# A change to a kernel

A Trainium2 kernel in raw Bass. Each change is traced through the code before it is run; then its result is given, and at the end why.

## The inputs

From the reference program:

~~~python
kernel_name = 'mk_adj_preln_d2_adj_128_b20718'
_drawn_inputs = setup_inputs
def setup_inputs(seed: int = 0):
    np.random.seed(seed)
    _w = jnp.asarray
    def _rec_inputs():
        import jax
        import jax.numpy as jnp
        _gk = jax.random.key(seed)
        x = -0.0005207 + 1.001 * jax.random.normal(jax.random.fold_in(_gk, 1), (8192, 128), jnp.float32)
        _a = jax.random.bernoulli(jax.random.fold_in(_gk, 2), 0.000488281, (8192, 8192))
        _a = jnp.logical_or(_a, jnp.swapaxes(_a, -1, -2))
        _a = jnp.logical_or(_a, jnp.eye(8192, dtype=bool))
        _af = _a.astype(jnp.float32)
        adj = _af
        return x, adj
    x, adj = _rec_inputs()
    def _L0_gnn_setup():
        import jax, jax.numpy as jnp
        import numpy as np
        N = 16384
        U = 128
        AVG_DEGREE = 32
        key = jax.random.key(seed)
        kx, ka, kw = jax.random.split(key, 3)
        x = jax.random.normal(kx, (N, U), dtype=jnp.float32)
        adj = (jax.random.uniform(ka, (N, N)) < AVG_DEGREE / N).astype(jnp.float32)
        W = jax.random.normal(kw, (U, U), dtype=jnp.float32) * 0.05
        b = jnp.zeros((U,), dtype=jnp.float32)
        return {'x': x, 'adj': adj, 'W': W, 'b': b}
    _L0_gnn_all = _L0_gnn_setup()
    _L0_gnn_in = {k: v for k, v in _L0_gnn_all.items() if k in ('W', 'b', )}
    del _L0_gnn_all
    def _L1_gnn_setup():
        import jax, jax.numpy as jnp
        import numpy as np
        N = 8192
        D_IN = 128
        D_OUT = 128
        key = jax.random.key(seed)
        k1, k2, k3, k4 = jax.random.split(key, 4)
        x = jax.random.normal(k1, (N, D_IN), dtype=jnp.float32)
        adj = jax.random.uniform(k2, (N, N), dtype=jnp.float32)
        W = jax.random.normal(k3, (D_OUT, D_IN), dtype=jnp.float32) * (1.0 / np.sqrt(D_IN))
        b = jax.random.normal(k4, (D_OUT,), dtype=jnp.float32) * 0.01
        return {'x': x, 'adj': adj, 'W': W, 'b': b}
    _L1_gnn_all = _L1_gnn_setup()
    _L1_gnn_in = {k: v for k, v in _L1_gnn_all.items() if k in ('W', 'b', )}
    del _L1_gnn_all
    return {
        "x": x,
        "adj": adj,
        "L0_gnn_W": _L0_gnn_in["W"],
        "L0_gnn_b": _L0_gnn_in["b"],
        "L1_gnn_W": _L1_gnn_in["W"],
        "L1_gnn_b": _L1_gnn_in["b"],
    }
def setup_inputs(seed=0):
    import zlib
    import numpy as np
    out = dict(_drawn_inputs(seed))
    spreads = {'L0_gnn_b': (0.0, 0.1)}
    factors = {'L1_gnn_b': 25.821}
    for name, (base, spread) in spreads.items():
        noise = np.random.default_rng([zlib.crc32(name.encode()), seed]).standard_normal(out[name].shape)
        drawn = base * np.exp(spread * noise) if base else spread * noise
        out[name] = jnp.asarray(drawn.astype(out[name].dtype))
    for name, factor in factors.items():
        out[name] = (out[name] * factor).astype(out[name].dtype)
    return out
~~~

## The kernel

This version passes the check below. Parts that the changes do not touch are left out, as marked.

~~~python
import math
import numpy as np
import concourse.bass as bass
from concourse import mybir
from contextlib import ExitStack
F32 = mybir.dt.float32
I32 = mybir.dt.int32
ALU = mybir.AluOpType
ACT = mybir.ActivationFunctionType
AX = mybir.AxisListType
F16 = mybir.dt.float16
E4 = mybir.dt.float8e4
E5 = mybir.dt.float8e5
U8 = mybir.dt.uint8
U32 = mybir.dt.uint32
U16 = mybir.dt.uint16
P = 128
N = 8192
D = 128
NB = N // P
CW = 512
CB = CW // P
NC = N // CW
TB = 4
TC = NB // TB
RING = 4
EPS = 1e-5
MAGIC = float(0x5F3759DF)
HUGE = 3e38
UB = 2 * TB
UC = NB // UB
WORDS = CW // 4
GB = 2
GC = UC // GB
GT = GB * UB // TB
MARK_RING = 8
TILE = TB * CW
MARK = 16.0
MARK_WORD = 0x10101010
MARK_BIT = 4
ONE_LOG = 5
ONE = 2.0 ** -ONE_LOG
LO = 64.0
H_SCALE = 4096.0
BIT = {0: 3, 4: 2, 2: 1, 6: 0, 1: 7, 5: 6, 3: 5, 7: 4}
NORM_PARTS = [16, 16, 16, 16]
H_PART = 8
SUM_BOUND = 93000.0
KEPT = 3
KEPT_AFTER = (4, 5, 5, 6, 7, 7, 8, 9, 9, 10, 11, 11)
COUNT_STEPS = 11
FEATURE_STEPS = 18
ACT_MARKED = [0, 1, 2, 3, 4, 5, 7, 9, 11, 13] + [TC + i for i in range(1, TC, 2)] + [g for g in range(2 * TC, 5 * TC) if g % 4 == 3]
AHEAD = {2 * TC + 7: (13, 14), 2 * TC + 11: (11, 12), 3 * TC + 7: (9, 10), 3 * TC + 11: (7, 8)}
AHEAD_COLUMNS = [c for pair in AHEAD.values() for c in pair]
FIRST_AHEAD = min(AHEAD_COLUMNS)
LATE = list(range(TC)) + ACT_MARKED[10:] + [c * TC + i for c in sorted(AHEAD_COLUMNS) for i in range(2)]
LATE_STEP = 4
H_BEFORE = {1: (0, 1), 2: (2,), 6: (3,), 8: (4,), 10: (5,), 12: (6,), 14: (7,)}
class Entry:
    def __init__(self, at, g, ahead=False):
        self.at, self.g, self.ahead = at, g, ahead
        self.c, self.i = g // TC, g % TC
        self.hole = not ahead and self.c in AHEAD_COLUMNS and self.i < 2
# ... lines 65 to 72 left out
ORDER = entries()
LOADED = [e for e in ORDER if not e.hole]
LOAD_AT = {e.g: a for a, e in enumerate(LOADED)}
OWN = {e.g: e.at for e in ORDER if not e.ahead}
GROUPS = len(ORDER) // 4
def units_of(r):
    return range(1 if ORDER[4 * r].hole else 0, 2)
def groups_upto(c):
    return OWN[c * TC + TC - 1] // 4 + 1
def marked_upto(at):
    return sum(e.g not in ACT_MARKED and not e.hole for e in ORDER[:at + 1])
def act_marked_upto(at):
    return sum(e.g in ACT_MARKED and not e.hole for e in ORDER[:at + 1])
def signed_upto(at):
    return sum(e.g not in LATE and not e.hole for e in ORDER[:at + 1])
def multiplied_upto(at):
    return sum(not e.hole for e in ORDER[:at + 1])
SIGNED = signed_upto(len(ORDER) - 1)
OWN_BEFORE = {e.at: max(h for h in AHEAD if OWN[h] < e.at) for e in ORDER if e.ahead}
AHEAD_AT = {e.c: e.at for e in ORDER if e.ahead and e.i == 0}
AHEAD_IN = {c: g // TC for g, pair in AHEAD.items() for c in pair}
SAVED_BY = {now + 1: 2 * sum(g < (now + 1) * TC for g in AHEAD) for now in sorted({g // TC for g in AHEAD})}
FINISH = {"sums out": 2, "project": 4, "bias": 7, "scale": 8, "sigmoid": 8, "gate": 10, "high": 11, "low": 14}
FINISH_FIRST = {"sums out": 1, "project": 3, "bias": 5, "scale": 6, "sigmoid": 5, "gate": 7, "high": 7, "low": None}
def finish_at(what, e):
    if e.ahead:
        return what == "low" and e.at == OWN[2 * TC + 7] + 2
    return e.c >= 1 and e.i == (FINISH_FIRST if e.c == 2 else FINISH)[what]
KEPT_UNPACK_AFTER = 3
COUNT_AFTER = (2, 3, 5, 6, 7, 9, 11, 11, 11, 13, 15)
COUNT_OUT_AFTER = 15
EARLY_OUT_LAG = 2
SECOND_ORDER = (3, 0, 4, 1, 5, 2, 6, 15, 7, 14, 8, 13, 9, 12, 10, 11)
THIRD_UNITS = ((0, 1), (2, 3), (6, 7), (4, 5))
PART_SLOTS = 8
def second_pieces(n):
    if n < KEPT:
        return [((UC - 1,), False)]
    first = n - 1
    units = list(range(first // 2, UC))
    return [(tuple(units[a:a + 2]), a == 0 and first % 2 == 1) for a in range(0, len(units), 2)]
class Piece:
    def __init__(self, step, n, units, half):
        self.step, self.n, self.units, self.half = step, n, units, half
    def blocks(self):
        for g, u in enumerate(self.units):
            for k in range(TB if self.half and g == 0 else 0, UB):
                yield u * UB + k, g, k
PIECES = [Piece(k, n, units, half) for k, n in enumerate(SECOND_ORDER) for units, half in second_pieces(n)]
PIECES += [Piece(NC + n, n, units, False) for n in range(NC) for units in THIRD_UNITS]
FIRST_PIECE = [min(m for m, piece in enumerate(PIECES) if piece.step == k) for k in range(2 * NC)] + [len(PIECES)]
PART_RANK = {n: r for r, n in enumerate(n for n in SECOND_ORDER if n >= KEPT)}
def project_blocks():
    sizes = [sum(len(list(piece.blocks())) for piece in PIECES if piece.step == k) for k in range(2 * NC)]
    at = [6]
    for k in range(1, 2 * NC):
        at.append(min(max(6, PROJECT_GAP - (sizes[k - 1] - at[k - 1])), sizes[k] - 2))
    return at
# ... lines 131 to 137 left out
PROJECT_GAP = 28
PROJECT_BLOCK = project_blocks()
MADE_AT = {n: k for k, n in enumerate(SECOND_ORDER)}
def chain(dve, step, start):
    count = [start]
    def link(ins):
        ins.then_inc(step, 1)
        count[0] = count[0] + 1
        dve.wait_ge(step, count[0])
    return link
RSQRT_STEPS = 11
SCALE_STEPS = 5 + RSQRT_STEPS
def rsqrt(nc, link, v, r, a):
    link(nc.vector.tensor_scalar(r.bitcast(I32), v.bitcast(I32), 1, None, ALU.logical_shift_right))
    link(nc.vector.tensor_scalar(r.bitcast(I32), r.bitcast(I32), -1.0, MAGIC, ALU.mult, ALU.add))
    for _ in range(3):
        link(nc.vector.scalar_tensor_tensor(a, r, -0.5, r, ALU.mult, ALU.mult))
        link(nc.vector.tensor_tensor(a, a, v, ALU.mult))
        link(nc.vector.scalar_tensor_tensor(r, a, 1.5, r, ALU.add, ALU.mult))
def norm_scales(nc, link, stats, total, var, rstd, tmp):
    st = stats.rearrange("p (j s) -> p j s", s=6)
    tot = total.rearrange("p (j s) -> p j s", s=2)
# ... lines 160 to 162 left out
    link(nc.vector.scalar_tensor_tensor(var, tot[:, :, 1], 1.0 / D, tmp, ALU.mult, ALU.add))
    link(nc.vector.tensor_scalar(var, var, EPS, None, ALU.add))
    rsqrt(nc, link, var, rstd, tmp)
class GeneralSignals:
    def __init__(self, sem):
        self.x_in = [sem(f"g_x_in{q}") for q in range(4)]
        self.tile_in = [sem(f"g_tile_in{s}") for s in range(RING)]
        self.tile_mm, self.tile_red, self.degstep = sem("g_tile_mm"), sem("g_tile_red"), sem("g_degstep")
        self.degacc_done, self.own_ready = sem("g_degacc_done"), sem("g_own_ready")
        self.nT_ready, self.z_done, self.zb_ready = sem("g_nT_ready"), sem("g_z_done"), sem("g_zb_ready")
        self.sig_ready, self.node_ready, self.gated = sem("g_sig_ready"), sem("g_node_ready"), sem("g_gated")
        self.xch_in = [sem("g_xch_in0"), sem("g_xch_in1")]
        self.xn_ready = sem("g_xn_ready")
        self.xn_out = [sem("g_xn_out0"), sem("g_xn_out1")]
        self.stat_done, self.scale_step, self.rs_done = sem("g_stat_done"), sem("g_scale_step"), sem("g_rs_done")
        self.stats_ready, self.xb_ready, self.out_ready = sem("g_stats_ready"), sem("g_xb_ready"), sem("g_out_ready")
        self.out_done = [sem("g_out_done0"), sem("g_out_done1")]
        self.neigh_done, self.ln_stat, self.ln_step = sem("g_neigh_done"), sem("g_ln_stat"), sem("g_ln_step")
        self.ln_ready, self.h_ready, self.deg_done = sem("g_ln_ready"), sem("g_h_ready"), sem("g_deg_done")
        self.dcol_done, self.dinv_step = sem("g_dcol_done"), sem("g_dinv_step")
def program(nc, x, adj, w0, b0, w1t, b1, out):
# ... lines 184 to 187 left out
    with ctx:
        def sb(name, shape, dt=F32):
            return ctx.enter_context(nc.sbuf_tensor(name, shape, dt))
        def pb(name):
            return ctx.enter_context(nc.psum_tensor(name, [P, CW], F32))
        def sem(name):
            return ctx.enter_context(nc.semaphore(name))
        xn_dram = nc.dram_tensor("xn_scratch", [P, NB * D], F32, kind="Internal").ap()
        part_dram = nc.dram_tensor("part_scratch", [(NC - KEPT) * P, CW], F32, kind="Internal").ap()
# ... lines 197 to 205 left out
        w_sb = sb("w_sb", [P, 2 * D])
        b_sb = sb("b_sb", [P, 2 * D])
        ident = sb("ident", [P, P])
        ident8 = sb("ident8", [P, P], E4)
        ones = sb("ones", [P, P])
# ... lines 211 to 213 left out
        stats = sb("stats", [P, NB * 6])
        mv = sb("mv", [P, NB * 2])
        var = sb("var", [P, NB])
        rstd = sb("rstd", [P, NB])
        tmp = sb("tmp", [P, NB])
        nmr = sb("nmr", [P, NB])
# ... lines 220 to 226 left out
        flag_f = sb("flag_f", [P, 1])
        flag = sb("flag", [P, 1], I32)
        s_row = sb("s_row", [P, D])
        alpha = sb("alpha", [P, 1])
        nT = sb("nT", [P, 2 * CW])
        stage = sb("stage", [P, CW])
        zb = sb("zb", [P, CW])
# ... lines 234 to 240 left out
        wsq, bound, wtmp = stage[:, 0:D], stage[:, D:2 * D], stage[:, 2 * D:3 * D]
# ... lines 242 to 246 left out
        kept_ps = [pb(f"kept{n}_ps") for n in range(KEPT)]
        z_ps = pb("z_ps")
        misc_ps = pb("misc_ps")
        deg_ps, differ_ps, scol_ps, wsum_ps = misc_ps[:, 0:CB], misc_ps[:, CB:CB + 1], misc_ps[:, 8:9], misc_ps[:, D:2 * D]
        G = GeneralSignals(sem)
        x_in = [sem(f"x_in{u}") for u in range(len(NORM_PARTS))]
        w_in, w1_in = sem("w_in"), sem("w1_in")
        act_marked, late_in, late_counted, late_ones = sem("act_marked"), [sem("late_in0"), sem("late_in1")], sem("late_counted"), sem("late_ones")
        tile_in = [sem(f"tile_in{s}") for s in range(RING)]
        ones_set, ident_zero, ident_set, ident8_set, row_zero = (
            sem("ones_set"), sem("ident_zero"), sem("ident_set"), sem("ident8_set"), sem("row_zero"))
        ln_stat, ln_step, ln_ready = sem("ln_stat"), sem("ln_step"), sem("ln_ready")
        hy_ready, hhi_ready, h_ready = sem("hy_ready"), sem("hhi_ready"), sem("h_ready")
        marked, counted, tile_mm = sem("marked"), sem("counted"), sem("tile_mm")
        pack4_ready, pack2_ready, bits_ready = sem("pack4_ready"), sem("pack2_ready"), sem("bits_ready")
        count_step, counted16, dcol_done, deg_done = sem("count_step"), sem("counted16"), sem("dcol_done"), sem("deg_done")
        wsq_ready, wsum_done, bound_step, s_ready, s_col_done, alpha_copied, alpha_ready = (
            sem("wsq_ready"), sem("wsum_done"), sem("bound_step"), sem("s_ready"), sem("s_col_done"), sem("alpha_copied"),
            sem("alpha_ready"))
        nT_ready, z_done, zb_ready, sig_ready = sem("nT_ready"), sem("z_done"), sem("zb_ready"), sem("sig_ready")
# ... lines 267 to 283 left out
        def blocks(buf, first, n):
            return buf[:, bass.ds(first * D, n * D)]
        def hi_of(node, j, n=1):
            return node[:, j * D:(j + n) * D]
        def lo_of(node, j, n=1):
            return node[:, (NB + j) * D:(NB + j + n) * D]
        def b3(ap):
            return ap.rearrange("p (j d) -> p j d", d=D)
        def bias(which):
            return b_sb[:, which * D:(which + 1) * D].unsqueeze(1).to_broadcast([P, CB, D])
        def half(buf, par):
            return buf[:, par * CW:(par + 1) * CW]
        def slot(i):
            return ring[:, (i % RING) * TILE:(i % RING + 1) * TILE]
        def loaded_slot(g):
            return slot(LOAD_AT[g])
        def tile_arrived(eng, g):
            eng.wait_ge(tile_in[LOAD_AT[g] % RING], 16 * (LOAD_AT[g] // RING + 1))
        def mark_tile(at):
            return marks[:, (at % MARK_RING) * TILE:(at % MARK_RING + 1) * TILE]
        def halves(buf):
            return buf[:, :].rearrange("p (h n) -> p h n", h=2)
        def saved_x(c):
            return bits[:, (c * UC + UC + UC // 2) * WORDS:(c * UC + UC + UC // 2) * WORDS + CW].bitcast(F32)
        def saved_y(c):
            return node_b[:, :].rearrange("p (h n) -> p h n", h=2)[:, :, c * CB * D // 2:(c + 1) * CB * D // 2]
        def part_slot(n):
            q = PART_RANK[n] % PART_SLOTS
            return parts_in[:, q * CW:(q + 1) * CW]
        def late_slot(e):
            return parts_in[:, (e % 2) * TILE:(e % 2 + 1) * TILE]
        def unpack_bit(dst, src, k):
            shift = ALU.logical_shift_left if BIT[k] < MARK_BIT else ALU.logical_shift_right
            return nc.vector.tensor_scalar(dst, src, abs(MARK_BIT - BIT[k]), MARK_WORD, shift, ALU.bitwise_and)
        def branch(eng, fast, general):
            eng.wait_ge(flag_ready, 1)
            found = eng.value_load(flag[0:1, 0:1], min_val=0, max_val=1)
            with eng.If(found == 0):
                fast()
            with eng.Else():
                for par in range(2):
                    eng.wait_ge(out_done[par], 16 * NC // 2)
                general()
        def chunks(eng, body):
            body(0, 0)
            with eng.Fori(1, NC // 2) as turn:
                body(turn, 1)
# ... lines 331 to 333 left out
            def load_x(a, n, arrived):
                sp.dma_start(b3(node_b[:, a * D:(a + n) * D]), x_v[:, a:a + n, :]).then_inc(arrived, 16)
            def load_tile(g):
                sp.dma_start(loaded_slot(g), adj_t[g, :, :]).then_inc(tile_in[LOAD_AT[g] % RING], 16)
# ... lines 338 to 364 left out
            def load_node(n):
                sp.dma_start(b3(half(xch, n % 2)), xn_v[:, n * CB:(n + 1) * CB, :]).then_inc(xch_in[n % 2], 16)
# ... lines 367 to 397 left out
            branch(sp, lambda: sp.wait_ge(flag_ready, 1), general)
        @block.gpsimd
        def _(pool):
            nc.gpsimd.memset(ident[:, :], 0.0).then_inc(ident_zero, 1)
            pool.wait_ge(ident_zero, 1)
            nc.gpsimd.affine_select(out=ident[:, :], in_=ident[:, :], compare_op=ALU.not_equal, fill=1.0, base=0,
                                    pattern=[[-1, P]], channel_multiplier=1).then_inc(ident_set, 1)
            for part in range(NB // H_PART):
                pool.wait_ge(hy_ready, part + 1)
                nc.gpsimd.tensor_scalar(hi_of(node_a16, part * H_PART, H_PART), blocks(node_b, part * H_PART, H_PART),
                                        1.0, 1.0, ALU.mult, ALU.mult).then_inc(hhi_ready, 1)
            for c in sorted(AHEAD_COLUMNS):
                pair = AHEAD_COLUMNS.index(c)
                pool.wait_ge(early_ready, c - KEPT + 1)
                pool.wait_ge(y_saved, pair + 1)
                nc.gpsimd.tensor_tensor(halves(stage), halves(stage), saved_y(c), ALU.add).then_inc(stage_added, 1)
                pool.wait_ge(sums_part, c - FIRST_AHEAD + 1)
                pool.wait_ge(x_saved, pair + 1)
                nc.gpsimd.tensor_tensor(half(nT, c % 2), half(nT, c % 2), saved_x(c), ALU.add).then_inc(nT_ready, 1)
            for k, n in enumerate(SECOND_ORDER):
                pool.wait_ge(hi2_ready, k + 1)
                nc.gpsimd.tensor_tensor(lo_of(node_a16, n * CB, CB), y[:, :], hi_of(node_a16, n * CB, CB),
                                        ALU.subtract).then_inc(node2_ready, 1)
            def general():
                def body(turn, least):
                    for par in range(2):
                        c = turn * 2 + par
                        if least == 0:
                            pool.wait_ge(G.node_ready, 2 * NC)
                        else:
                            pool.wait_ge(G.neigh_done, c - 1)
                        nc.gpsimd.tensor_copy(half(own, par), blocks(node_a, c * CB, CB)).then_inc(G.own_ready, 1)
                chunks(pool, body)
            branch(pool, lambda: pool.wait_ge(flag_ready, 1), general)
        @block.tensor
        def _(pe):
            def settle():
                pe.sem_inc(settled, 1)
# ... lines 436 to 463 left out
            def kept_block(c, n, q):
                j = (c - 2) * CB + q
                byte = kept_marks[:, (n * CB + q) * CW:(n * CB + q + 1) * CW]
                nc.tensor.matmul(kept_ps[n][:, :], hi_of(node_b16, j), byte.bitcast(E4), start=(j == 0), stop=False)
                return nc.tensor.matmul(kept_ps[n][:, :], lo_of(node_b16, j), byte.bitcast(E5), start=False, stop=False)
# ... lines 469 to 498 left out
            for e in ORDER:
# ... lines 500 to 537 left out
                    last.then_inc(tile_mm, 1)
                    if c == 0 and i == 9:
                        pe.wait_ge(wsq_ready, 1)
                        nc.tensor.matmul(wsum_ps, ones[:, :], wsq, start=True, stop=True).then_inc(wsum_done, 1)
                    if c == 1 and i == 6:
                        pe.wait_ge(s_ready, 1)
                        nc.tensor.matmul(scol_ps, s_row[:, :], first_row[:, :], start=True, stop=True).then_inc(s_col_done, 1)
                    if finish_at("project", e):
                        project(c - 1, w_sb[:, 0:D])
# ... lines 547 to 646 left out
        @block.scalar
        def _(act):
            act.dma_start(w_sb[:, 0:D], w0).then_inc(w_in, 16)
            act.dma_start(b_sb[:, 0:D], b0.to_broadcast([P, D])).then_inc(w_in, 16)
            def act_mark(e):
                tile_arrived(act, e.g)
                if e.at >= MARK_RING:
                    act.wait_ge(tile_mm, multiplied_upto(e.at - MARK_RING))
                    act.wait_ge(pack4_ready, (e.at - MARK_RING) // GT + 1)
                nc.scalar.mul(mark_tile(e.at), loaded_slot(e.g), MARK).then_inc(act_marked, 1)
            def save_x(c):
                act.wait_ge(x_done, AHEAD_COLUMNS.index(c) + 1)
                nc.scalar.mul(saved_x(c), acc_ps[(AHEAD_IN[c] + 1) % 2][:, :], 1 / (ONE * H_SCALE)).then_inc(x_saved, 1)
            def save_y(c):
                act.wait_ge(tile_mm, multiplied_upto(AHEAD_AT[c] + 1))
                act.wait_ge(alpha_ready, 1)
                nc.scalar.activation(saved_y(c), early_ps[:, :].rearrange("p (h n) -> p h n", h=2), ACT.Identity,
                                     scale=alpha[:, 0:1]).then_inc(y_saved, 1)
            def early_store(c):
                act.wait_ge(stage_added, c - FIRST_AHEAD + 1)
                act.dma_start(part_v[c - KEPT, :, :], stage[:, :]).then_inc(part_out, 16)
            def make_h(part):
                first = part * H_PART
                act.wait_ge(ln_ready, 1 + [sum(NORM_PARTS[:q + 1]) > first for q in range(len(NORM_PARTS))].index(True))
                for j in range(first, first + H_PART):
                    last = nc.scalar.activation(blocks(node_b, j, 1), blocks(node_b, j, 1), ACT.Relu,
                                                bias=nmr[:, j:j + 1], scale=rstd[:, j:j + 1])
                last.then_inc(hy_ready, 1)
            def sums_out(t):
                act.wait_ge(tile_mm, multiplied_upto(OWN[t * TC + TC - 1]))
                if t >= 2:
                    act.wait_ge(z_done, t - 1)
                nc.scalar.mul(half(nT, t % 2), acc_ps[t % 2][:, :], 1 / (ONE * H_SCALE)
                              ).then_inc(sums_part if t in AHEAD_COLUMNS else nT_ready, 1)
            def early_out(c):
                act.wait_ge(tile_mm, multiplied_upto(OWN[c * TC + c - 2]))
                if c == KEPT:
                    act.wait_ge(alpha_ready, 1)
                else:
                    act.wait_ge(part_out, 16 * (c - KEPT))
                nc.scalar.activation(stage[:, :], early_ps[:, :], ACT.Identity, scale=alpha[:, 0:1]).then_inc(early_ready, 1)
                if c not in AHEAD_COLUMNS:
                    act.wait_ge(early_ready, c - KEPT + 1)
                    act.dma_start(part_v[c - KEPT, :, :], stage[:, :]).then_inc(part_out, 16)
            def sigmoid(t):
                act.wait_ge(zb_ready, t + 1)
                nc.scalar.activation(sig[:, :], zb[:, :], ACT.Sigmoid).then_inc(sig_ready, 1)
            def high_part(c):
                act.wait_ge(yn_ready, c + 1)
                nc.scalar.mul(hi_of(node_b16, c * CB, CB), y[:, :], -1 / LO).then_inc(hi_ready, 1)
            for e in ORDER:
                    c, i, g = e.c, e.i, e.g
                    if e.ahead:
                        first, second = AHEAD[OWN_BEFORE[e.at]]
                        if (c, i) == (second, 1):
                            save_x(first)
                            save_y(first)
                        continue
                    if g in ACT_MARKED:
                        act_mark(e)
                    for part in H_BEFORE.get(g + 1, ()):
                        make_h(part)
                    if g not in LATE:
                        tile_arrived(act, g)
                        if signed_upto(e.at) > 1:
# ... lines 712 to 751 left out
            def store_out(n):
                act.wait_ge(out_ready, n + 1)
                act.dma_start(out_v[:, n * CB:(n + 1) * CB, :], b3(half(xnew, n % 2))).then_inc(out_done[n % 2], 16)
# ... lines 755 to 768 left out
            def fast():
                for par in range(2):
                    act.wait_ge(out_done[par], 16 * NC // 2)
# ... lines 772 to 821 left out
        def _(dve):
            def norm_stats(stat, arrived, a, n):
                dve.wait_ge(arrived, 16)
                for j in range(a, a + n):
                    last = nc.vector.bn_stats(stats[:, j * 6:j * 6 + 6], node_b[:, j * D:(j + 1) * D])
                last.then_inc(stat, 1)
            def norm_rest(sems, part, a, n, scale):
                stat, step, ready = sems
                s = slice(a, a + n)
                dve.wait_ge(stat, part + 1)
                link = chain(dve, step, (SCALE_STEPS + 1) * part)
                norm_scales(nc, link, stats[:, a * 6:(a + n) * 6], mv[:, a * 2:(a + n) * 2], var[:, s], rstd[:, s], tmp[:, s])
                link(nc.vector.tensor_scalar(rstd[:, s], rstd[:, s], scale, None, ALU.mult))
                twice_mean = mv[:, a * 2:(a + n) * 2].rearrange("p (j s) -> p j s", s=2)[:, :, 0]
                nc.vector.scalar_tensor_tensor(nmr[:, s], twice_mean, -0.5, rstd[:, s], ALU.mult, ALU.mult).then_inc(ready, 1)
            def first_stats(part):
                norm_stats(ln_stat, x_in[part], sum(NORM_PARTS[:part]), NORM_PARTS[part])
            def first_rest(part):
                norm_rest((ln_stat, ln_step, ln_ready), part, sum(NORM_PARTS[:part]), NORM_PARTS[part], H_SCALE)
            def h_low(part):
                dve.wait_ge(hhi_ready, part + 1)
                nc.vector.tensor_tensor(lo_of(node_a16, part * H_PART, H_PART), blocks(node_b, part * H_PART, H_PART),
                                        hi_of(node_a16, part * H_PART, H_PART), ALU.subtract).then_inc(h_ready, 1)
            def mark(e):
                tile_arrived(dve, e.g)
                if e.at >= MARK_RING:
                    dve.wait_ge(tile_mm, multiplied_upto(e.at - MARK_RING))
                nc.vector.tensor_scalar(mark_tile(e.at), loaded_slot(e.g), 1.0, MARK, ALU.is_equal, ALU.mult).then_inc(marked, 1)
            def pack_half(r):
                first, u = (r * GT % MARK_RING) * TILE, units_of(r)
                m = marks[:, first:first + GT * TILE].bitcast(U32).rearrange("p (g h w) -> p g h w", g=GB, h=2)
                dve.wait_ge(marked, marked_upto((r + 1) * GT - 1))
                dve.wait_ge(act_marked, act_marked_upto((r + 1) * GT - 1))
                nc.vector.scalar_tensor_tensor(pack4.rearrange("p (g w) -> p g w", g=GB)[:, u[0]:, :], m[:, u[0]:, 0, :], 1,
                                               m[:, u[0]:, 1, :], ALU.logical_shift_left, ALU.bitwise_or).then_inc(pack4_ready, 1)
            def pack_again(r):
                dve.wait_ge(pack4_ready, r + 1)
                u = units_of(r)
                p4 = pack4.rearrange("p (g h w) -> p g h w", g=GB, h=2)
                nc.vector.scalar_tensor_tensor(pack2.rearrange("p (g w) -> p g w", g=GB)[:, u[0]:, :], p4[:, u[0]:, 0, :], 2,
                                               p4[:, u[0]:, 1, :], ALU.logical_shift_left, ALU.bitwise_or).then_inc(pack2_ready, 1)
            def pack_last(r):
                dve.wait_ge(pack2_ready, r + 1)
                u, e = units_of(r), ORDER[r * GT]
                p2 = pack2.rearrange("p (g h w) -> p g h w", g=GB, h=2)
                if e.ahead:
                    pair = sorted((e.c, ORDER[r * GT + 2].c))
                    to = bits_v[:, pair[0]:pair[1] + 1, 0, :]
                else:
                    to = bits_v[:, e.c, e.i // 2 + u[0]:e.i // 2 + GB, :]
                nc.vector.scalar_tensor_tensor(to, p2[:, u[0]:, 0, :], 4, p2[:, u[0]:, 1, :],
                                               ALU.logical_shift_right, ALU.bitwise_or).then_inc(bits_ready, 1)
# ... lines 874 to 877 left out
                def fields(to, of, shift, mask):
                    if shift:
                        link(nc.vector.tensor_scalar(to, of, shift, mask, ALU.logical_shift_right, ALU.bitwise_and))
                    else:
                        link(nc.vector.tensor_scalar(to, of, mask, None, ALU.bitwise_and))
                def plus(to, of, z, op=ALU.add):
                    link(nc.vector.tensor_tensor(to.bitcast(U16), of.bitcast(U16), z.bitcast(U16), op))
# ... lines 885 to 907 left out
            def count_columns(c):
                if c > 0:
                    dve.wait_ge(dcol_done, c)
                nc.vector.tensor_scalar(count16[:, :], count_a[:, 0:WORDS].bitcast(U8), 1.0, None, ALU.mult, ALU.add,
                                        accum_out=one_count[:, c:c + 1]).then_inc(counted16, 1)
            def degrees(c):
                dve.wait_ge(dcol_done, c + 1)
                nc.vector.tensor_scalar(deg[:, c * CB:(c + 1) * CB], deg_ps, 1.0, None, ALU.add).then_inc(deg_done, 1)
# ... lines 916 to 923 left out
            def add_bias(t):
                dve.wait_ge(z_done, t + 1)
                if t > 0:
                    dve.wait_ge(sig_ready, t)
                nc.vector.tensor_tensor(b3(zb[:, :]), b3(z_ps[:, :]), bias(0), ALU.add).then_inc(zb_ready, 1)
            def scale_z(c):
                dve.wait_ge(zb_ready, c + 1)
                s4 = s_row[:, :].unsqueeze(1).to_broadcast([P, CB, D])
                nc.vector.tensor_tensor(b3(y[:, :]), b3(zb[:, :]), s4, ALU.mult).then_inc(zs_ready, 1)
            def gate(c):
                dve.wait_ge(zs_ready, c + 1)
                dve.wait_ge(sig_ready, c + 1)
                nc.vector.scalar_tensor_tensor(y[:, :], y[:, :], -LO, sig[:, :], ALU.mult, ALU.mult).then_inc(yn_ready, 1)
            def low_part(c):
                dve.wait_ge(hi_ready, c + 1)
                nc.vector.scalar_tensor_tensor(lo_of(node_b16, c * CB, CB), hi_of(node_b16, c * CB, CB), -LO, y[:, :],
                                               ALU.mult, ALU.subtract).then_inc(node_ready, 1)
            def feature_scales(step):
                link = chain(dve, bound_step, step)
                newton = (step - 3) % 3
                if step == 0:
                    dve.wait_ge(wsum_done, 1)
                    link(nc.vector.tensor_scalar(wsq, wsum_ps, 1e-30, None, ALU.add))
                elif step == 1:
                    link(nc.vector.tensor_scalar(bound.bitcast(I32), wsq.bitcast(I32), 1, None, ALU.logical_shift_right))
                elif step == 2:
                    link(nc.vector.tensor_scalar(bound.bitcast(I32), bound.bitcast(I32), -1.0, MAGIC, ALU.mult, ALU.add))
                elif step < 12 and newton == 0:
                    link(nc.vector.scalar_tensor_tensor(wtmp, bound, -0.5, bound, ALU.mult, ALU.mult))
                elif step < 12 and newton == 1:
                    link(nc.vector.tensor_tensor(wtmp, wtmp, wsq, ALU.mult))
                elif step < 12:
                    link(nc.vector.scalar_tensor_tensor(bound, wtmp, 1.5, bound, ALU.add, ALU.mult))
                elif step == 12:
                    link(nc.vector.tensor_tensor(bound, bound, wsq, ALU.mult))
                elif step == 13:
                    link(nc.vector.scalar_tensor_tensor(wtmp, b_sb[:, 0:D], -1.0, b_sb[:, 0:D], ALU.mult, ALU.max))
                elif step == 14:
                    link(nc.vector.scalar_tensor_tensor(bound, bound, SUM_BOUND, wtmp, ALU.mult, ALU.add))
                elif step == 15:
                    link(nc.vector.tensor_scalar(bound, bound, 1e-18, None, ALU.max))
                elif step == 16:
                    link(nc.vector.tensor_scalar(bound.bitcast(I32), bound.bitcast(I32), 0x7F800000, None, ALU.bitwise_and))
                elif step == 17:
                    nc.vector.tensor_scalar(s_row[:, :].bitcast(I32), bound.bitcast(I32), -1.0, float((127 + 127 + 14) << 23),
                                            ALU.mult, ALU.add).then_inc(s_ready, 1)
                    dve.wait_ge(s_ready, 1)
            def scale_back():
                dve.wait_ge(s_col_done, 1)
                nc.vector.tensor_copy(alpha[:, :], scol_ps).then_inc(alpha_copied, 1)
                dve.wait_ge(alpha_copied, 1)
                nc.vector.tensor_scalar(alpha[:, :].bitcast(I32), alpha[:, :].bitcast(I32), -1.0,
                                        float((127 + 127 + ONE_LOG) << 23), ALU.mult, ALU.add).then_inc(alpha_ready, 1)
            nc.vector.memset(ones[:, :], 1.0).then_inc(ones_set, 1)
            nc.vector.memset(ones16[:, :], 1.0).then_inc(ones_set, 1)
            nc.vector.memset(first_row[:, :], 0.0).then_inc(row_zero, 1)
            dve.wait_ge(row_zero, 1)
            nc.vector.memset(first_row[0:1, :], 1.0).then_inc(ones_set, 1)
            for part in range(2):
                first_stats(part)
                first_rest(part)
            for e in ORDER:
                    c, i, g = e.c, e.i, e.g
                    r, place = e.at // GT, e.at % GT
                    if g not in ACT_MARKED and g not in (8, 10) and not e.hole:
                        mark(e)
                    if c == 0 and i % 2 == 0 and i != 6:
                        h_low(i // 2)
                    if g == 2:
                        first_stats(2)
                        first_rest(2)
                    if g == 6:
                        first_stats(3)
                        mark(ORDER[8])
                        h_low(3)
                        first_rest(3)
                        mark(ORDER[10])
                    if place == 0 and r > 0:
                        pack_half(r - 1)
                    if place == 1 and r > 0:
                        pack_again(r - 1)
                    if place == 2 and r > 0:
                        pack_last(r - 1)
                    if c == 0 and i == 8:
                        dve.wait_ge(w_in, 32)
                        nc.vector.tensor_tensor(wsq, w_sb[:, 0:D], w_sb[:, 0:D], ALU.mult).then_inc(wsq_ready, 1)
                    if c == 0 and i == 10:
                        dve.wait_ge(ident_set, 1)
                        nc.vector.tensor_scalar(ident8[:, :], ident[:, :], ONE, None, ALU.mult, saturate=False).then_inc(ident8_set, 1)
                    step = 2 * (g - 12)
                    if 0 <= step < FEATURE_STEPS:
                        feature_scales(step)
                        feature_scales(step + 1)
                    if c == 1 and i == 9:
                        scale_back()
                    if finish_at("low", e):
# ... lines 1020 to 1069 left out
            def unpack_upto(end):
                for m in range(made[0], min(end, len(PIECES))):
                    if m == FIRST_PIECE[NC]:
                        dve.wait_ge(ident8_set, 1)
                    unpack(m)
                    made[0] = m + 1
# ... lines 1076 to 1108 left out
            def prepare_out(n):
                par = n % 2
                if n == 0:
                    dve.wait_ge(w1_in, 32)
                dve.wait_ge(xch_in[par], 16 * (NC // 2 + n // 2 + 1))
                nc.vector.tensor_tensor(b3(half(xch, par)), b3(half(xch, par)), bias(1), ALU.add).then_inc(xb_ready, 1)
# ... lines 1115 to 1268 left out
def kernel(x, adj, L0_gnn_W, L0_gnn_b, L1_gnn_W, L1_gnn_b):
# ... lines 1270 to 1281 left out
    args = [nc.dram_tensor(k, a.shape, mybir.dt.from_np(a.dtype), kind="ExternalInput").ap() for k, a in arrays.items()]
    out = nc.dram_tensor("out", (P, NB * D), F32, kind="ExternalOutput").ap()
# ... lines 1284 to 1287 left out
~~~

## The check

Each version is built for the chip and then run in the instruction-level simulator with its race detector on. The run must end, and the outputs must be finite and agree with the reference within bounds. A version can fail by a data race, a semaphore race, a deadlock, NaN or inf, wrong values, a read of memory that it has not written, or a refusal by the build. The simulator fills memory that was never written with NaN and refuses most reads of bytes that still belong to an earlier tile.

## Change 1, to the kernel above

~~~diff
--- before.py
+++ after.py
@@ -44,19 +44,19 @@
 H_SCALE = 4096.0
 BIT = {0: 3, 4: 2, 2: 1, 6: 0, 1: 7, 5: 6, 3: 5, 7: 4}
 NORM_PARTS = [16, 16, 16, 16]
+SCALED = [(0, 16), (16, 16), (32, 32)]
+SCALED_QUARTERS = [1, 2, 4]
 H_PART = 8
 SUM_BOUND = 93000.0
 KEPT = 3
 KEPT_AFTER = (4, 5, 5, 6, 7, 7, 8, 9, 9, 10, 11, 11)
 COUNT_STEPS = 11
-FEATURE_STEPS = 18
-ACT_MARKED = [0, 1, 2, 3, 4, 5, 7, 9, 11, 13] + [TC + i for i in range(1, TC, 2)] + [g for g in range(2 * TC, 5 * TC) if g % 4 == 3]
+ACT_MARKED = [1, 3, 4, 5, 7, 9, 11, 13] + [TC + i for i in range(1, TC, 2)] + [g for g in range(2 * TC, 5 * TC) if g % 4 == 3]
 AHEAD = {2 * TC + 7: (13, 14), 2 * TC + 11: (11, 12), 3 * TC + 7: (9, 10), 3 * TC + 11: (7, 8)}
 AHEAD_COLUMNS = [c for pair in AHEAD.values() for c in pair]
 FIRST_AHEAD = min(AHEAD_COLUMNS)
-LATE = list(range(TC)) + ACT_MARKED[10:] + [c * TC + i for c in sorted(AHEAD_COLUMNS) for i in range(2)]
+LATE = list(range(TC)) + [g for g in ACT_MARKED if g >= TC] + [c * TC + i for c in sorted(AHEAD_COLUMNS) for i in range(2)]
 LATE_STEP = 4
-H_BEFORE = {1: (0, 1), 2: (2,), 6: (3,), 8: (4,), 10: (5,), 12: (6,), 14: (7,)}
 class Entry:
     def __init__(self, at, g, ahead=False):
         self.at, self.g, self.ahead = at, g, ahead
@@ -163,6 +163,13 @@
     link(nc.vector.scalar_tensor_tensor(var, tot[:, :, 1], 1.0 / D, tmp, ALU.mult, ALU.add))
     link(nc.vector.tensor_scalar(var, var, EPS, None, ALU.add))
     rsqrt(nc, link, var, rstd, tmp)
+def spread_of(nc, link, stats, total, var, tmp, scale, ready):
+    st = stats.rearrange("p (j s) -> p j s", s=6)
+    tot = total.rearrange("p (j s) -> p j s", s=2)
+    link(nc.vector.tensor_tensor(tot, st[:, :, 1:3], st[:, :, 4:6], ALU.add))
+    link(nc.vector.tensor_tensor(tmp, st[:, :, 1], st[:, :, 4], ALU.subtract))
+    link(nc.vector.scalar_tensor_tensor(tmp, tmp, 0.25 * scale, tmp, ALU.mult, ALU.mult))
+    nc.vector.scalar_tensor_tensor(var, tot[:, :, 1], scale / D, tmp, ALU.mult, ALU.add).then_inc(ready, 1)
 class GeneralSignals:
     def __init__(self, sem):
         self.x_in = [sem(f"g_x_in{q}") for q in range(4)]
@@ -227,6 +234,7 @@
         flag_f = sb("flag_f", [P, 1])
         flag = sb("flag", [P, 1], I32)
         s_row = sb("s_row", [P, D])
+        eps_col = sb("eps_col", [P, 1])
         alpha = sb("alpha", [P, 1])
         nT = sb("nT", [P, 2 * CW])
         stage = sb("stage", [P, CW])
@@ -247,7 +255,8 @@
         kept_ps = [pb(f"kept{n}_ps") for n in range(KEPT)]
         z_ps = pb("z_ps")
         misc_ps = pb("misc_ps")
-        deg_ps, differ_ps, scol_ps, wsum_ps = misc_ps[:, 0:CB], misc_ps[:, CB:CB + 1], misc_ps[:, 8:9], misc_ps[:, D:2 * D]
+        deg_ps, differ_ps, scol_ps = misc_ps[:, 0:CB], misc_ps[:, CB:CB + 1], misc_ps[:, 8:9]
+        wsum_ps, bias_ps = misc_ps[:, D:2 * D], misc_ps[:, 2 * D:3 * D]
         G = GeneralSignals(sem)
         x_in = [sem(f"x_in{u}") for u in range(len(NORM_PARTS))]
         w_in, w1_in = sem("w_in"), sem("w1_in")
@@ -256,10 +265,12 @@
         ones_set, ident_zero, ident_set, ident8_set, row_zero = (
             sem("ones_set"), sem("ident_zero"), sem("ident_set"), sem("ident8_set"), sem("row_zero"))
         ln_stat, ln_step, ln_ready = sem("ln_stat"), sem("ln_step"), sem("ln_ready")
+        eps_set, var_ready, root_ready, bias_zero = sem("eps_set"), sem("var_ready"), sem("root_ready"), sem("bias_zero")
         hy_ready, hhi_ready, h_ready = sem("hy_ready"), sem("hhi_ready"), sem("h_ready")
         marked, counted, tile_mm = sem("marked"), sem("counted"), sem("tile_mm")
         pack4_ready, pack2_ready, bits_ready = sem("pack4_ready"), sem("pack2_ready"), sem("bits_ready")
         count_step, counted16, dcol_done, deg_done = sem("count_step"), sem("counted16"), sem("dcol_done"), sem("deg_done")
+        bound_rooted = sem("bound_rooted")
         wsq_ready, wsum_done, bound_step, s_ready, s_col_done, alpha_copied, alpha_ready = (
             sem("wsq_ready"), sem("wsum_done"), sem("bound_step"), sem("s_ready"), sem("s_col_done"), sem("alpha_copied"),
             sem("alpha_ready"))
@@ -398,6 +409,7 @@
             branch(sp, lambda: sp.wait_ge(flag_ready, 1), general)
         @block.gpsimd
         def _(pool):
+            nc.gpsimd.memset(b_sb[:, 0:D], 0.0).then_inc(bias_zero, 1)
             nc.gpsimd.memset(ident[:, :], 0.0).then_inc(ident_zero, 1)
             pool.wait_ge(ident_zero, 1)
             nc.gpsimd.affine_select(out=ident[:, :], in_=ident[:, :], compare_op=ALU.not_equal, fill=1.0, base=0,
@@ -538,7 +550,8 @@
                     last.then_inc(tile_mm, 1)
                     if c == 0 and i == 9:
                         pe.wait_ge(wsq_ready, 1)
-                        nc.tensor.matmul(wsum_ps, ones[:, :], wsq, start=True, stop=True).then_inc(wsum_done, 1)
+                        nc.tensor.matmul(wsum_ps, ones[:, :], wsq, start=True, stop=True)
+                        nc.tensor.matmul(bias_ps, ones[:, :], b_sb[:, 0:D], start=True, stop=True).then_inc(wsum_done, 1)
                     if c == 1 and i == 6:
                         pe.wait_ge(s_ready, 1)
                         nc.tensor.matmul(scol_ps, s_row[:, :], first_row[:, :], start=True, stop=True).then_inc(s_col_done, 1)
@@ -647,7 +660,8 @@
         @block.scalar
         def _(act):
             act.dma_start(w_sb[:, 0:D], w0).then_inc(w_in, 16)
-            act.dma_start(b_sb[:, 0:D], b0.to_broadcast([P, D])).then_inc(w_in, 16)
+            act.wait_ge(bias_zero, 1)
+            act.dma_start(b_sb[0:1, 0:D], b0).then_inc(w_in, 16)
             def act_mark(e):
                 tile_arrived(act, e.g)
                 if e.at >= MARK_RING:
@@ -667,11 +681,15 @@
                 act.dma_start(part_v[c - KEPT, :, :], stage[:, :]).then_inc(part_out, 16)
             def make_h(part):
                 first = part * H_PART
-                act.wait_ge(ln_ready, 1 + [sum(NORM_PARTS[:q + 1]) > first for q in range(len(NORM_PARTS))].index(True))
+                act.wait_ge(ln_ready, 1 + [a + n > first for a, n in SCALED].index(True))
                 for j in range(first, first + H_PART):
                     last = nc.scalar.activation(blocks(node_b, j, 1), blocks(node_b, j, 1), ACT.Relu,
                                                 bias=nmr[:, j:j + 1], scale=rstd[:, j:j + 1])
                 last.then_inc(hy_ready, 1)
+            def root(part):
+                a, n = SCALED[part]
+                act.wait_ge(var_ready, part + 1)
+                nc.scalar.activation(rstd[:, a:a + n], var[:, a:a + n], ACT.Sqrt, bias=eps_col[:, 0:1]).then_inc(root_ready, 1)
             def sums_out(t):
                 act.wait_ge(tile_mm, multiplied_upto(OWN[t * TC + TC - 1]))
                 if t >= 2:
@@ -694,8 +712,15 @@
             def high_part(c):
                 act.wait_ge(yn_ready, c + 1)
                 nc.scalar.mul(hi_of(node_b16, c * CB, CB), y[:, :], -1 / LO).then_inc(hi_ready, 1)
+            act.wait_ge(eps_set, 1)
+            root(0)
+            make_h(0)
+            make_h(1)
+            root(1)
             for e in ORDER:
                     c, i, g = e.c, e.i, e.g
+                    if g == 5:
+                        root(2)
                     if e.ahead:
                         first, second = AHEAD[OWN_BEFORE[e.at]]
                         if (c, i) == (second, 1):
@@ -704,8 +729,14 @@
                         continue
                     if g in ACT_MARKED:
                         act_mark(e)
-                    for part in H_BEFORE.get(g + 1, ()):
-                        make_h(part)
+                    if g == 1:
+                        make_h(2)
+                        make_h(3)
+                    if g in (5, 7, 9, 11):
+                        make_h((g + 3) // 2)
+                    if g == 13:
+                        act.wait_ge(wsum_done, 1)
+                        nc.scalar.activation(bound, wsum_ps, ACT.Sqrt).then_inc(bound_rooted, 1)
                     if g not in LATE:
                         tile_arrived(act, g)
                         if signed_upto(e.at) > 1:
@@ -836,8 +867,23 @@
                 nc.vector.scalar_tensor_tensor(nmr[:, s], twice_mean, -0.5, rstd[:, s], ALU.mult, ALU.mult).then_inc(ready, 1)
             def first_stats(part):
                 norm_stats(ln_stat, x_in[part], sum(NORM_PARTS[:part]), NORM_PARTS[part])
-            def first_rest(part):
-                norm_rest((ln_stat, ln_step, ln_ready), part, sum(NORM_PARTS[:part]), NORM_PARTS[part], H_SCALE)
+            def first_spread(part):
+                a, n = SCALED[part]
+                dve.wait_ge(ln_stat, SCALED_QUARTERS[part])
+                spread_of(nc, chain(dve, ln_step, 7 * part), stats[:, a * 6:(a + n) * 6], mv[:, a * 2:(a + n) * 2],
+                          var[:, a:a + n], tmp[:, a:a + n], H_SCALE ** -2, var_ready)
+            def first_scales(part):
+                a, n = SCALED[part]
+                v, r, t = var[:, a:a + n], rstd[:, a:a + n], tmp[:, a:a + n]
+                dve.wait_ge(var_ready, part + 1)
+                dve.wait_ge(root_ready, part + 1)
+                link = chain(dve, ln_step, 7 * part + 3)
+                link(nc.vector.reciprocal(r, r))
+                link(nc.vector.scalar_tensor_tensor(t, r, -0.5, r, ALU.mult, ALU.mult))
+                link(nc.vector.scalar_tensor_tensor(t, v, EPS * H_SCALE ** -2, t, ALU.add, ALU.mult))
+                link(nc.vector.scalar_tensor_tensor(r, t, 1.5, r, ALU.add, ALU.mult))
+                twice_mean = mv[:, a * 2:(a + n) * 2].rearrange("p (j s) -> p j s", s=2)[:, :, 0]
+                nc.vector.scalar_tensor_tensor(nmr[:, a:a + n], twice_mean, -0.5, r, ALU.mult, ALU.mult).then_inc(ln_ready, 1)
             def h_low(part):
                 dve.wait_ge(hhi_ready, part + 1)
                 nc.vector.tensor_tensor(lo_of(node_a16, part * H_PART, H_PART), blocks(node_b, part * H_PART, H_PART),
@@ -938,36 +984,18 @@
                 dve.wait_ge(hi_ready, c + 1)
                 nc.vector.scalar_tensor_tensor(lo_of(node_b16, c * CB, CB), hi_of(node_b16, c * CB, CB), -LO, y[:, :],
                                                ALU.mult, ALU.subtract).then_inc(node_ready, 1)
-            def feature_scales(step):
-                link = chain(dve, bound_step, step)
-                newton = (step - 3) % 3
-                if step == 0:
-                    dve.wait_ge(wsum_done, 1)
-                    link(nc.vector.tensor_scalar(wsq, wsum_ps, 1e-30, None, ALU.add))
-                elif step == 1:
-                    link(nc.vector.tensor_scalar(bound.bitcast(I32), wsq.bitcast(I32), 1, None, ALU.logical_shift_right))
-                elif step == 2:
-                    link(nc.vector.tensor_scalar(bound.bitcast(I32), bound.bitcast(I32), -1.0, MAGIC, ALU.mult, ALU.add))
-                elif step < 12 and newton == 0:
-                    link(nc.vector.scalar_tensor_tensor(wtmp, bound, -0.5, bound, ALU.mult, ALU.mult))
-                elif step < 12 and newton == 1:
-                    link(nc.vector.tensor_tensor(wtmp, wtmp, wsq, ALU.mult))
-                elif step < 12:
-                    link(nc.vector.scalar_tensor_tensor(bound, wtmp, 1.5, bound, ALU.add, ALU.mult))
-                elif step == 12:
-                    link(nc.vector.tensor_tensor(bound, bound, wsq, ALU.mult))
-                elif step == 13:
-                    link(nc.vector.scalar_tensor_tensor(wtmp, b_sb[:, 0:D], -1.0, b_sb[:, 0:D], ALU.mult, ALU.max))
-                elif step == 14:
-                    link(nc.vector.scalar_tensor_tensor(bound, bound, SUM_BOUND, wtmp, ALU.mult, ALU.add))
-                elif step == 15:
-                    link(nc.vector.tensor_scalar(bound, bound, 1e-18, None, ALU.max))
-                elif step == 16:
-                    link(nc.vector.tensor_scalar(bound.bitcast(I32), bound.bitcast(I32), 0x7F800000, None, ALU.bitwise_and))
-                elif step == 17:
-                    nc.vector.tensor_scalar(s_row[:, :].bitcast(I32), bound.bitcast(I32), -1.0, float((127 + 127 + 14) << 23),
-                                            ALU.mult, ALU.add).then_inc(s_ready, 1)
-                    dve.wait_ge(s_ready, 1)
+            def feature_scales():
+                link = chain(dve, bound_step, 0)
+                dve.wait_ge(wsum_done, 1)
+                link(nc.vector.tensor_copy(b_sb[:, 0:D], bias_ps))
+                link(nc.vector.scalar_tensor_tensor(wtmp, b_sb[:, 0:D], -1.0, b_sb[:, 0:D], ALU.mult, ALU.max))
+                dve.wait_ge(bound_rooted, 1)
+                link(nc.vector.scalar_tensor_tensor(bound, bound, SUM_BOUND, wtmp, ALU.mult, ALU.add))
+                link(nc.vector.tensor_scalar(bound, bound, 1e-18, None, ALU.max))
+                link(nc.vector.tensor_scalar(bound.bitcast(I32), bound.bitcast(I32), 0x7F800000, None, ALU.bitwise_and))
+                nc.vector.tensor_scalar(s_row[:, :].bitcast(I32), bound.bitcast(I32), -1.0, float((127 + 127 + 14) << 23),
+                                        ALU.mult, ALU.add).then_inc(s_ready, 1)
+                dve.wait_ge(s_ready, 1)
             def scale_back():
                 dve.wait_ge(s_col_done, 1)
                 nc.vector.tensor_copy(alpha[:, :], scol_ps).then_inc(alpha_copied, 1)
@@ -979,41 +1007,58 @@
             nc.vector.memset(first_row[:, :], 0.0).then_inc(row_zero, 1)
             dve.wait_ge(row_zero, 1)
             nc.vector.memset(first_row[0:1, :], 1.0).then_inc(ones_set, 1)
-            for part in range(2):
-                first_stats(part)
-                first_rest(part)
-            for e in ORDER:
+            nc.vector.memset(eps_col[:, :], EPS * H_SCALE ** -2).then_inc(eps_set, 1)
+            first_stats(0)
+            first_spread(0)
+            first_scales(0)
+            mark(ORDER[0])
+            first_stats(1)
+            first_spread(1)
+            h_low(0)
+            first_scales(1)
+            h_low(1)
+            first_stats(2)
+            mark(ORDER[2])
+            h_low(2)
+            first_stats(3)
+            first_spread(2)
+            pack_half(0)
+            first_scales(2)
+            mark(ORDER[6])
+            h_low(3)
+            pack_again(0)
+            pack_last(0)
+            h_low(4)
+            mark(ORDER[8])
+            pack_half(1)
+            dve.wait_ge(w_in, 32)
+            nc.vector.tensor_tensor(wsq, w_sb[:, 0:D], w_sb[:, 0:D], ALU.mult).then_inc(wsq_ready, 1)
+            h_low(5)
+            mark(ORDER[10])
+            pack_again(1)
+            pack_last(1)
+            dve.wait_ge(ident_set, 1)
+            nc.vector.tensor_scalar(ident8[:, :], ident[:, :], ONE, None, ALU.mult, saturate=False).then_inc(ident8_set, 1)
+            h_low(6)
+            mark(ORDER[12])
+            pack_half(2)
+            h_low(7)
+            mark(ORDER[14])
+            mark(ORDER[15])
+            pack_again(2)
+            pack_last(2)
+            feature_scales()
+            for e in ORDER[TC:]:
                     c, i, g = e.c, e.i, e.g
                     r, place = e.at // GT, e.at % GT
-                    if g not in ACT_MARKED and g not in (8, 10) and not e.hole:
+                    if g not in ACT_MARKED and not e.hole:
                         mark(e)
-                    if c == 0 and i % 2 == 0 and i != 6:
-                        h_low(i // 2)
-                    if g == 2:
-                        first_stats(2)
-                        first_rest(2)
-                    if g == 6:
-                        first_stats(3)
-                        mark(ORDER[8])
-                        h_low(3)
-                        first_rest(3)
-                        mark(ORDER[10])
-                    if place == 0 and r > 0:
+                    if place == 0:
                         pack_half(r - 1)
-                    if place == 1 and r > 0:
+                    if place == 1:
                         pack_again(r - 1)
-                    if place == 2 and r > 0:
+                    if place == 2:
                         pack_last(r - 1)
-                    if c == 0 and i == 8:
-                        dve.wait_ge(w_in, 32)
-                        nc.vector.tensor_tensor(wsq, w_sb[:, 0:D], w_sb[:, 0:D], ALU.mult).then_inc(wsq_ready, 1)
-                    if c == 0 and i == 10:
-                        dve.wait_ge(ident_set, 1)
-                        nc.vector.tensor_scalar(ident8[:, :], ident[:, :], ONE, None, ALU.mult, saturate=False).then_inc(ident8_set, 1)
-                    step = 2 * (g - 12)
-                    if 0 <= step < FEATURE_STEPS:
-                        feature_scales(step)
-                        feature_scales(step + 1)
                     if c == 1 and i == 9:
                         scale_back()
                     if finish_at("low", e):
~~~

### Trace

1. The hunks in the diff's order.
- Constants: `SCALED`, `SCALED_QUARTERS` are new. `ACT_MARKED` loses 0 and 2. `LATE` filters `g >= TC`. `FEATURE_STEPS`, `H_BEFORE` go.
- `spread_of` is added (mv, tmp, var).
- `eps_col` in SBUF; `bias_ps = misc_ps[:, 256:384]`.
- Semaphores `eps_set`, `var_ready`, `root_ready`, `bias_zero`, `bound_rooted`.
- GpSimd: memset of `b_sb[:, 0:D]`.
- TensorE: a second matmul into `bias_ps`, which carries `wsum_done`.
- ScalarE: one-row bias DMA, `root`, new `make_h` placement, a Sqrt of `wsum_ps` into `bound`.
- VectorE: `first_spread`, `first_scales`, a shorter `feature_scales`, and column 0 written out by hand.

2. Constants. The old `ACT_MARKED[10:]` skipped 0,1,2,3,4,5,7,9,11,13, which leaves the entries from TC up. The new filter keeps the same entries, so `LATE` is unchanged. The marks of column 0 divide into ScalarE 1,3,4,5,7,9,11,13 and VectorE 0,2,6,8,10,12,14,15. The straight-line code calls `mark` on exactly those eight, in ascending order, so counts from `marked_upto` name the right tiles.

3. `ln_step` values. `first_spread(part)` starts at 7*part and makes three links; `first_scales` starts at 7*part+3 and makes four. Part 0 ends at 7, part 1 runs 7 to 14, part 2 runs 14 to 21. The issue order is spread 0, scales 0, spread 1, scales 1, spread 2, scales 2, so each wait meets only its own increment.

4. Are same-engine results read too early? The Trainium skill's VectorE page says a read after write on that engine needs a semaphore. In `spread_of` the three writers are linked, and `var` is signalled by `var_ready`, on which `first_scales` waits. `r` comes from ScalarE under `root_ready`. Each Newton step is linked, and `nmr` reads the linked `r` and the earlier-linked `mv`.

5. Values. With s = H_SCALE**-2, var holds s·variance: M2·s/D plus 0.25·s·diff². `Sqrt(var + EPS*s)` gives sqrt(variance+EPS)/4096, and its reciprocal is 4096·rstd. The Newton step is r·(1.5 − 0.5·r²·(v+EPS·s)), the right form for that target. The old extra multiply by H_SCALE is therefore properly gone. `eps_col` is set before `eps_set`, on which ScalarE waits before `root(0)`.

6. `make_h` waits. Part 0 has first=0 and part 1 first=8, so both want `ln_ready` 1. Parts 2 and 3 (16, 24) want 2, and parts 4 to 7 want 3. All eight are issued in order: 0,1 before the loop, 2,3 at g=1, then (5+3)//2=4, 5, 6, 7 at g=5,7,9,11. `hy_ready` reaches 8. In-place writes over `node_b` come after the statistics: `ln_ready` 3 follows `ln_stat` 4, since `SCALED_QUARTERS[2]` is 4.

7. Is there a cycle at the start? `first_scales(0)` needs `root(0)`, which needs `var_ready` 1 and `eps_set`. `h_low(0)` needs `make_h(0)`, released by `ln_ready` 1. `first_scales(1)` needs `root(1)`, issued after `make_h(1)`, whose wait is met. `h_low(2)` needs `make_h(2)`, behind `act_mark(1)`. `pack_half(0)` needs `marked` 2 (tiles 0, 2) and `act_marked` 2 (1, 3), and `act_mark(3)` sits before `root(2)`. `first_scales(2)` needs `root(2)` at g=5, behind `act_mark(4)`, which has no ring wait since at=4 < 8. No edge points backwards.

8. The middle of column 0. `h_low(4)` needs `make_h(4)`, at g=5. `mark(8)` needs `tile_mm` 1. `pack_half(1)` needs `marked` 3 and `act_marked` 5 (through 7). `h_low(5)` needs g=7. `mark(10)` needs `tile_mm` 3. ScalarE's `act_mark(9)` needs `tile_mm` 2 and `pack4_ready` 1. `h_low(6)` follows g=9, `mark(12)` needs `tile_mm` 5, and `pack_half(2)` needs `act_marked` 7. `act_mark(11)` asks `tile_mm` 4 and `pack4_ready` 1. `h_low(7)` follows `make_h(7)` at g=11. Every multiply asked for is of a tile whose `h_low` has been issued: tile 4 uses part 2, tile 6 part 3, tile 7 part 3.

9. Reuse of marks, pack4 and pack2. `mark(8)` overwrites slot 0, read by `pack_half(0)`; `pack_again(0)`, before it, waits for `pack4_ready` 1. `mark(12)` overwrites slot 4, and `pack_again(1)` has waited for 2. `mark(16)` overwrites slot 0 after `pack_again(2)` waited for 3. `pack_half(1)` overwrites pack4 after `pack_last(0)` waited for `pack2_ready`. `pack_again(1)` overwrites pack2 after waiting on `pack_half(1)`, issued behind `pack_last(0)` on a FIFO engine. `pack_half(3)` comes at ORDER[16], place 0, r=4.

10. The bias path. The memset of all rows signals `bias_zero`; ScalarE waits, then issues the DMA to row 0. `w_in` still totals 32, VectorE waits for 32 before `wsq`, and TensorE waits `wsq_ready` before reading `b_sb`. The memset and DMA therefore both precede the matmul. Ones times a matrix with one nonzero row copies the bias to every partition. VectorE overwrites `b_sb` only after `wsum_done`, past that read. `add_bias` reads it later on VectorE, after linked steps.

11. Does the second `start=True` spoil `wsum_ps`? It lies in the same bank, but the skill's PSUM page says `first_mm` clears bits and not data, and nothing accumulates onto `wsum_ps` again. Matmuls complete in order, so `wsum_done` on the second covers the first. The old wsum matmul already cleared the bank's bits at this point.

12. `bound` and `wsq` are separate slices of `stage`. ScalarE writes `bound` after `wsum_done`, and VectorE reads it after `bound_rooted`; `wtmp` is a third slice. Dropping 1e-30 is harmless, since a sum of 128 squared weights is well above zero. The later max with 1e-18 remains. Scaling by a power of two is undone by `alpha`.

13. Do ScalarE and VectorE meet in the misc bank? ScalarE reads `wsum_ps` and VectorE runs `tensor_copy(b_sb[:, 0:D], bias_ps)`, each behind `wsum_done` only. `bound_rooted` is awaited after the copy, so nothing orders these two reads. The PSUM page says colliding reads of one bank and quadrant raise an error on silicon. Both accesses read disjoint columns and neither writes, so there is no conflict over values; whether the race detector reports read against read is not shown. In time VectorE has `h_low(7)`, two marks, `pack_again(2)` and `pack_last(2)` before the copy, while ScalarE has one mark after `make_h(7)`. Overlap is likely avoided, though not excluded.

14. Waits of g=13: `act_mark(13)` needs `tile_mm` 6 and `pack4_ready` 2. `wsum_done` needs tile 9, whose `h_low(4)` comes before `wsq` on VectorE. `mark(14)` needs `tile_mm` 7 and `mark(15)` 8, so `feature_scales` is reached. TensorE's `s_ready` wait is at column 1, i=6.

15. The new loop starts at ORDER[TC:], so column 0 no longer passes through the omitted tail of the body. The visible column-0 work (marks, h_low, packs, wsq, ident8) is all reproduced. Whether that tail held column-0 work is in left-out lines; so are the SP load waits. `eps_col` adds little space.

16. Forecast: the counts, values and cross-engine orders that can be read all agree. The riskiest new access is the pair of unordered reads of the misc bank in step 13. It involves no write: the writer is closed by `wsum_done`, and later users by `dve.wait_ge(bound_rooted, 1)`. A pass is expected, with a bank conflict as the chief alternative.

Verdict before the run: it passes the check (chance of passing: 77 in 100).

### Result

The version failed with a data race.

~~~text
PsumBankConflict: PSUM bank conflict (core 0): DVE READ(misc_ps) and the earlier Activation READ(misc_ps) both use PSUM bank 7, partitions 0-31, and nothing orders them: the earlier instruction is Activation instruction #78 and engine DVE is only synchronized with Activation instructions through #76.
Prior Instruction I-11305 : ACT Activation wait:S[wsum_done]>=1 out=[dt.float32@stage_set+128:[[512, 128], [1, 128]]] in=[dt.float32@misc_ps_set+128:[[512, 128], [1, 128]], 0, 1, 0] func=ActivationFunctionType.Sqrt  update:S[bound_rooted]++1
Current Instruction I-13198 : DVE TensorCopy wait:S[wsum_done]>=1 out=[dt.float32@b_sb_set:[[256, 128], [1, 128]]] in=[dt.float32@misc_ps_set+256:[[512, 128], [1, 128]]]  update:S[bound_step]++1
~~~

## Trying a fix

Step 13 found this. Activation #78 is the Sqrt from misc_ps+128 (wsum_ps); the DVE copy reads misc_ps+256 (bias_ps), both in bank 7, both behind wsum_done only. DVE knows Activation through #76. The wait on bound_rooted must come before the copy.

~~~diff
--- before.py
+++ after.py
@@ -988,7 +988,7 @@
                 link = chain(dve, bound_step, 0)
                 dve.wait_ge(wsum_done, 1)
+                dve.wait_ge(bound_rooted, 1)
                 link(nc.vector.tensor_copy(b_sb[:, 0:D], bias_ps))
                 link(nc.vector.scalar_tensor_tensor(wtmp, b_sb[:, 0:D], -1.0, b_sb[:, 0:D], ALU.mult, ALU.max))
-                dve.wait_ge(bound_rooted, 1)
                 link(nc.vector.scalar_tensor_tensor(bound, bound, SUM_BOUND, wtmp, ALU.mult, ALU.add))
                 link(nc.vector.tensor_scalar(bound, bound, 1e-18, None, ALU.max))
~~~

The copy now starts after the Sqrt that increments bound_rooted has completed, so the two reads of the bank are ordered. The same wait stood two instructions later, and the Sqrt needs neither of them, so no cycle and no changed count arises. Later misc_ps writes that follow VectorE's signals inherit the order. What remains is a fault hidden behind this one, likely in column 0's hand-written order or in left-out lines. Chance of passing: 86 in 100.

The patched version passed the check.

The run confirms that ordering the two reads clears the report and that the check finds no second fault behind it; the patched version was not run on a chip. That the column degree writes of `misc_ps` are ordered rests on this run, since they stand in left-out lines. The patch cures the fault: VectorE's copy now starts only after ScalarE's Sqrt has completed. It gives up the possible overlap of that Sqrt with the copy and the `wtmp` instruction. Both matmuls, the one-row bias load and the Sqrt all stay.

## Why change 1 failed

The deciding rule is in the message and on the Trainium skill's PSUM page: accesses of two engines to one bank and quadrant must be ordered, reads against reads and disjoint columns included. Before the change, VectorE alone read `wsum_ps` in `feature_scales`, so its own queue kept that read apart from its later ones. A chip is exposed too: the page measured error 1004 and wrong data for ScalarE and VectorE reads that overlap. Whether these two would overlap in time is not run.

The trace in hindsight. Step 13 reached the exact pair and said that "nothing orders these two reads", then let it go. It argued that "neither writes, so there is no conflict over values". The PSUM page says the opposite: colliding readers mostly get wrong data.

It also left open whether the detector reports reads against reads; the run shows that it does. The estimate that "Overlap is likely avoided" is timing, not order.

Step 16 then said that the cross-engine orders that can be read "all agree", although step 13 had found a pair without an order. The line `dve.wait_ge(bound_rooted, 1)` that it names does order later users, but in the failing version it stands below `tensor_copy(b_sb[:, 0:D], bias_ps)`, so it cannot order the copy. The patched version has the same wait above it.

The recounts of marks, packs, `ln_step` and `tile_mm` in steps 2, 3, 8 and 9 hold.

To carry over. When a change gives a second engine an access to a PSUM bank, find the semaphore that orders it against every other engine's access to that bank and quadrant, reads and disjoint columns included. A common wait on the producer does not order two readers, nor does a wait placed after the access.
